# A change to a kernel

A Trainium2 kernel in raw Bass. Each change is traced through the code before it is run; then its result is given, and at the end why.

## The inputs

From the reference program:

~~~python
kernel_name = 'mk_adaln_attn_ffn_d1_seqx_r8_47c608'
~~~

The reference program's inputs, by name, type and shape:

~~~text
x: float32 [64, 32, 512]
itok_Bx16_0_63: int32 [64, 16]
itok_B_207_1644: int32 [64]
itok_B_0_30: int32 [64]
L0_cond_Wq: float32 [4096, 512]
L0_cond_Wk: float32 [1024, 512]
L0_cond_Wv: float32 [1024, 512]
L0_cond_Wo: float32 [512, 4096]
L0_cond_q_norm_w: float32 [128]
L0_cond_k_norm_w: float32 [128]
L0_cond_k_cache: float32 [64, 32, 8, 128]
L0_cond_v_cache: float32 [64, 32, 8, 128]
L0_attn_w_qkv: float32 [6144, 512]
L0_attn_w_dense: float32 [512, 4096]
L0_cond2_weights: float32 [32, 32, 32]
L0_ffn_W_base: float32 [512, 512]
L0_ffn_b_base: float32 [512]
L0_ffn_W_gate: float32 [8, 512]
L0_ffn_A: float32 [8, 16, 512]
L0_ffn_B: float32 [8, 512, 16]
~~~

## The kernel

This version passes the check below. Parts that the changes do not touch are left out, as marked.

~~~python
import math
from contextlib import ExitStack
import numpy as np
import concourse.bass as bass
from concourse import mybir
F32 = mybir.dt.float32
F32R = mybir.dt.float32r
BF16 = mybir.dt.bfloat16
I32 = mybir.dt.int32
ACT = mybir.ActivationFunctionType
ALU = mybir.AluOpType
AX = mybir.AxisListType
B, S, HID = 64, 32, 512
TOK = B * S
P = 128
D, HQ, HK = 128, 32, 8
G = HQ // HK
PAGES, PSIZE, NPP = 64, 32, 16
# ... lines 19 to 21 left out
SEQ = P // S
# ... lines 23 to 28 left out
EPS = 1e-6
# ... lines 30 to 37 left out
def cached_loads(nc, c, scratch):
    k_pool = c["k_pool"][:, :].rearrange("p (a n) -> p a n", a=PAGES)
# ... lines 40 to 44 left out
    def gather_k(pool, b, slot):
        for half in range(2):
# ... lines 47 to 50 left out
            for k in range(NPP // 2):
                m = pool.tensor_copy(k_slots[slot][:, first + k, :], k_pool[:, bass.ds(page[k], 1), :].rearrange("p o n -> p (o n)"))
        m.then_inc(c["k_gathered"], 1)
    c.update(load_q=load_q, load_k_own=load_k_own, gather_k=gather_k)
def stage1(nc, c, a, scratch):
    UN = TILES // 2
    VU = UN
    RU = 2 * UN
    QM = HK * NT * G
    QN = HK * NT
    POOL_PIECES = 8
    with ExitStack() as opened:
        hold = opened.enter_context
        k_pool = c["k_pool"]
        quarter = PAGES // 4 * HK * PSIZE
        x_raw = k_pool[:, 0:quarter].rearrange("p (s k n) -> p s k n", s=2, k=KC)
        rot = k_pool[:, 0:quarter].rearrange("p (z b g s) -> p z b g s", z=2, g=G, s=S)
        rot_rows = k_pool[:, 0:quarter].rearrange("p (z b n) -> p z b n", z=2, n=GS)
        tab_cos = k_pool[:, quarter:quarter + TOK]
        tab_sin = k_pool[:, quarter + TOK:quarter + 2 * TOK]
        sq = k_pool[:, 3 * quarter:4 * quarter].rearrange("p (z g n) -> p z g n", z=2, g=G)
        tab_k = k_pool[:, 2 * quarter:3 * quarter].rearrange("p (t k d) -> p k t d", k=2, d=D)
        early = k_pool[:, 3 * quarter:4 * quarter]
        x_hi = hold(nc.sbuf_tensor("x_hi", [P, KC, TOK], F32R))
        x_lo = hold(nc.sbuf_tensor("x_lo", [P, KC, TOK], F32R))
        early_tiles = c["early_tiles"]
        w_raw, turning, by_cos, by_sin, squares = (early_tiles[k] for k in ("w_raw", "turning", "by_cos", "by_sin", "squares"))
        w_hi = [early_tiles["w_hi0"], hold(nc.sbuf_tensor("w_hi1", [P, KC * 512], F32R))]
        w_lo = [early_tiles["w_lo0"], hold(nc.sbuf_tensor("w_lo1", [P, KC * 512], F32R))]
# ... lines 80 to 86 stand in the diff
        ps_proj = hold(nc.psum_tensor("ps_proj", [P, 2, 2, 512], F32))
        ps_turn = hold(nc.psum_tensor("ps_turn", [P, 2, 2, 512], F32))
        x_loaded = [hold(nc.semaphore(f"x_loaded{k}")) for k in range(2)]
        x_piece = [hold(nc.semaphore(f"x_piece{t}")) for t in range(NT)]
        w_piece = [hold(nc.semaphore(f"w_piece{q}")) for q in range(KC)]
        x_hi_piece = hold(nc.semaphore("x_hi_piece"))
        x_lo_piece = hold(nc.semaphore("x_lo_piece"))
        w_lo_piece = hold(nc.semaphore("w_lo_piece"))
        x_hi_done = hold(nc.semaphore("x_hi_done"))
        x_lo_done = hold(nc.semaphore("x_lo_done"))
        w_loaded = hold(nc.semaphore("w_loaded"))
        w_hi_done = hold(nc.semaphore("w_hi_done"))
        w_lo_done = hold(nc.semaphore("w_lo_done"))
        proj_done = hold(nc.semaphore("proj_done"))
        proj_free = hold(nc.semaphore("proj_free"))
# ... lines 102 to 107 stand in the diff
        turned_done = hold(nc.semaphore("turned_done"))
        store_free = [hold(nc.semaphore(f"store{k}_free")) for k in range(2)]
        v_copied = hold(nc.semaphore("v_copied"))
        eps_set = hold(nc.semaphore("eps_set"))
        const_loaded = hold(nc.semaphore("const_loaded"))
        pos_ready = hold(nc.semaphore("pos_ready"))
        sines = hold(nc.semaphore("sines"))
        tables_done = hold(nc.semaphore("tables_done"))
        ident_step = hold(nc.semaphore("ident_step"))
        own_set = hold(nc.semaphore("own_set"))
        tab_ready = hold(nc.semaphore("tab_ready"))
        tab_turned = hold(nc.semaphore("tab_turned"))
        tab_copied = hold(nc.semaphore("tab_copied"))
        q_done = hold(nc.semaphore("q_done"))
        q_free = hold(nc.semaphore("q_free"))
        q_squared = hold(nc.semaphore("q_squared"))
        q_sin_done = hold(nc.semaphore("q_sin_done"))
        q_rotated = hold(nc.semaphore("q_rotated"))
# ... lines 126 to 129 left out
        q_root_done = hold(nc.semaphore("q_root_done"))
        q_inv_step = hold(nc.semaphore("q_inv_step"))
        q_inv_done = hold(nc.semaphore("q_inv_done"))
        q_scale_done = hold(nc.semaphore("q_scale_done"))
        block = hold(nc.Block())
        angle = turning[:, 0, :].rearrange("p (t f) -> p t f", f=HALF)
        turns = turning[:, 1, :].rearrange("p (t f) -> p t f", f=HALF)
        sin_t = by_cos[:, :].rearrange("p (t f) -> p t f", f=HALF)
        cos_t = by_sin[:, :].rearrange("p (t f) -> p t f", f=HALF)
        key_i = early[:, 0:L].bitcast(I32)
        freq = early[:, 512:512 + HALF]
        half_rows = slice(0, HALF), slice(HALF, D)
        swapped = [turning[:, k // 2, k % 2 * 512:(k % 2 + 1) * 512] for k in range(4)]
        bank = [ps_proj[:, k // 2, k % 2, :] for k in range(4)]
        tab_bank = [ps_turn[:, k // 2, k % 2, :] for k in range(4)]
        sums_rows = turned[:, 0, 0:512]
        wk_row = early[:, 768:896]
        len_i = early[:, 1024:1024 + TILES].bitcast(I32)
# ... lines 148 to 157 stand in the diff
                sp.sem_inc(store_free[k], 16)
                sp.sem_inc(q_store_free[k], 16)
            def load_x(span):
                src = a["xT"][:, span * SPAN:(span + 1) * SPAN].rearrange("(k p) n -> p k n", p=P)
                sp.dma_start(x_raw[:, span % 2, :, :], src).then_inc(x_loaded[span % 2], 16)
            def load_x_piece(t):
                src = a["xT"][:, t * P:(t + 1) * P].rearrange("(k p) n -> p k n", p=P)
                sp.dma_start(x_raw[:, 0, :, t * P:(t + 1) * P], src).then_inc(x_piece[t], 16)
            load_x_piece(0)
            for q in range(KC):
                part = slice(q * 512, (q + 1) * 512)
                sp.dma_start(w_raw[:, part], a["w1"][0][:, part]).then_inc(w_piece[q], 16)
            for t in range(1, NT):
                load_x_piece(t)
            load_x(1)
            sp.dma_start(freq, a["freq"].to_broadcast([P, HALF])).then_inc(const_loaded, 16)
            sp.dma_start(w_cols[:, :], a["qw_cols"]).then_inc(const_loaded, 16)
            sp.dma_start(wk_row, a["kw"].to_broadcast([P, D])).then_inc(const_loaded, 16)
            for s in range(SEQ):
                r = slice(s * S, (s + 1) * S)
                sp.dma_start(len_i[r, :], a["lens_t"][s:s + 1, :].to_broadcast([S, TILES])).then_inc(const_loaded, 16)
                sp.dma_start(c["subj"][r, :], a["subj_t"][s:s + 1, :].to_broadcast([S, TILES])).then_inc(const_loaded, 16)
            sp.dma_start(c["len_all"][:, :], a["lens"].to_broadcast([P, B])).then_inc(const_loaded, 16)
# ... lines 181 to 185 left out
            def load_pool(part, piece, pieces):
                size = quarter // pieces
                first = part * quarter + piece * size
                cols = slice(first, first + size)
                sp.dma_start(k_pool[:, cols], a["kpool"][:, cols]).then_inc(c["pool_loaded"], 16)
            def next_w(blk):
                if isinstance(blk, int) and blk == 0:
                    sp.wait_ge(w_lo_piece, KC)
                else:
                    sp.wait_ge(w_lo_done, blk)
                sp.dma_start(w_raw[:, :], a["w1"][bass.ds(blk + 1, 1)].rearrange("o p n -> p (o n)")).then_inc(w_loaded, 16)
            def store_v(u, half, done):
                sp.wait_ge(v_copied, done)
                for h in range(2):
                    dst = scratch["v_pages"][u * 2:u * 2 + 2, half * 2 + h, :, :, :].rearrange("t q s n -> (q s) t n")
                    src = turned[:, u % 2, :].rearrange("p (t h n) -> p t h n", t=2, h=2)[:, :, h, :]
                    sp.dma_start(dst, src).then_inc(store_free[u % 2], 16)
            def q_block(i, cb):
                blk = i * 2 + cb
                next_w(blk + 1)
                for span in range(NT):
                    sp.wait_ge(q_rotated, blk * (NT * G) + span * G + G + 2)
# ... lines 208 to 220 stand in the diff
                    src = turned[:, u % 2, :].rearrange("p (b n) -> p b n", n=GS)
                    dst = scratch["kT"][b0:b0 + 2 * SEQ, :, cb, :].rearrange("b p n -> p b n")
                    sp.dma_start(dst, src).then_inc(store_free[u % 2], 16)
# ... lines 224 to 232 stand in the diff
            with sp.Fori(0, 4) as i:
                for cb in range(2):
                    q_block(i, cb)
            for cb in range(2):
                k_block(cb)
            sp.wait_ge(rotated, RU + 1)
            for u in range(UN):
                store_v(u, 1, UN + u + 1)
                if u < 4:
                    for k in range(2):
                        load_pool(2, 2 * u + k, POOL_PIECES)
            for k in range(2):
                sp.wait_ge(store_free[k], 16 + 16 * (VU + RU // 2 + UN))
            sp.wait_ge(const_loaded, 16 * (5 + 2 * SEQ))
        @block.gpsimd
        def _(pool):
            pool.memset(c["ident"][:, :], 0.0).then_inc(ident_step, 1)
            for s in range(SEQ):
                pool.wait_ge(ident_step, s + 1)
                pool.iota(c["tok_i"][s * S:(s + 1) * S, :], pattern=[[0, 1]], base=0, channel_multiplier=1).then_inc(ident_step, 1)
            pool.wait_ge(ident_step, SEQ + 1)
            pool.iota(key_i[:, :], pattern=[[1, L]], base=0, channel_multiplier=0).then_inc(ident_step, 1)
            pool.wait_ge(ident_step, SEQ + 2)
            pool.affine_select(out=c["ident"][:, :], in_=c["ident"][:, :], compare_op=ALU.not_equal, fill=1.0,
                               base=0, pattern=[[-1, P]], channel_multiplier=1).then_inc(ident_step, 1)
            pool.memset(ones[:, :], 1.0).then_inc(ident_step, 1)
            pool.sem_inc(q_sums_kept, 1)
            kept = q_sums.rearrange("p (h b) -> p h b", h=HK)
            with pool.Fori(0, 4) as i:
                for cb in range(2):
                    for span in range(NT):
# ... lines 264 to 275 stand in the diff
                pool.wait_ge(q_store_free[k], 16 + 16 * HK * NT // 2)
# ... lines 277 to 282 stand in the diff
        def _(act):
            act.sem_inc(turned_done, 2)
            act.sem_inc(squared, 1)
            def x_high_piece(t):
                toks = slice(t * P, (t + 1) * P)
                act.wait_ge(x_piece[t], 16)
                act.activation(x_hi[:, :, toks], x_raw[:, 0, :, toks], ACT.Copy).then_inc(x_hi_piece, 1)
            def x_high(span):
                toks = slice(span * SPAN, (span + 1) * SPAN)
                act.wait_ge(x_loaded[span % 2], 16 * ((span + 1) // 2))
                act.activation(x_hi[:, :, toks], x_raw[:, span % 2, :, :], ACT.Copy).then_inc(x_hi_done, 1)
            def split(slot, load, q):
                part = slice(q * 512, (q + 1) * 512)
                if isinstance(load, int) and load == 0:
                    act.wait_ge(w_piece[q], 16)
                elif q == 0:
                    act.wait_ge(w_loaded, load * 16)
                act.activation(w_hi[slot][:, part], w_raw[:, part], ACT.Copy).then_inc(w_hi_done, 1)
            def squares_of(r, blk, u):
                act.wait_ge(proj_done, r + VU + 1)
                act.wait_ge(squared, r + 1)
                for t in range(2):
                    for g in range(G):
                        col = (2 * u + t) * G + g
                        m = act.activation(squares[:, t * G + g, :], ps_proj[:, u % 2, t, g * D:(g + 1) * D], ACT.Square,
                                           accum_out=sums[:, bass.ds(blk, 1), col:col + 1].rearrange("p o n -> p (o n)"))
                m.then_inc(squared, 1)
            def root_of(cb, u):
                r = cb * UN + u
                act.wait_ge(squared, r + 2)
                act.activation(root[:, cb * UN + u, :], sums[:, HK + cb, u * 8:(u + 1) * 8], ACT.Sqrt, bias=eps[:, 0:1], scale=1.0 / D).then_inc(root_done, 1)
            def turn_copy(r, half, u):
                act.wait_ge(turn_done, r + 3)
                act.wait_ge(store_free[u % 2], half * 16 + 16)
                for t in range(2):
                    src = ps_turn[:, u % 2, t, :].rearrange("p (g b s) -> p g b s", g=G, b=SEQ)
                    dst = turned[:, u % 2, t * 512:(t + 1) * 512].rearrange("p (b g s) -> p g b s", g=G, b=SEQ)
# ... lines 320 to 339 left out
                    act.wait_ge(q_done, m + 1)
                    act.wait_ge(q_sin_done, m + 1)
                    for to, of in (half_rows, half_rows[::-1]):
                        act.activation(swapped[g][to, :], bank[g][of, :], ACT.Copy)
                    if g == 0:
                        act.wait_ge(q_sums_done, blk * NT + span + 1)
                    act.activation(sq[:, span % 2, g, :], bank[g], ACT.Square).then_inc(q_squared, 1)
                    if j % 2 == 1 and j < 2 * KC:
                        split(cb, blk + 2, j // 2)
            def k_block(cb):
                for u in range(UN):
                    r = cb * UN + u
                    ahead = cb + (u + 2) // UN
                    if not (cb == 1 and u >= UN - 2):
                        squares_of(r + 2, HK + ahead, (u + 2) % UN)
                        root_of(ahead, (u + 2) % UN)
                    if r == 0:
                        act.wait_ge(q_sums_kept, QN + 1)
# ... lines 358 to 366 stand in the diff
            for t in range(1, NT):
                x_high_piece(t)
            x_high(1)
            for u in range(UN):
                if 0 < u < 3:
                    x_high(u + 1)
                if u == 3:
                    act.wait_ge(pos_ready, 1)
                    act.activation(sin_t, angle, ACT.Sin).then_inc(sines, 1)
                    act.activation(cos_t, angle, ACT.Sin, scale=0.5).then_inc(sines, 1)
                v_copy(u, u, u // 2 * 2)
                if 2 <= u < KC + 2:
                    split(1, 1, u - 2)
                if u in (5, 6):
                    tables(u - 5)
            act.wait_ge(eps_set, 1)
            act.wait_ge(tables_done, 1)
            with act.Fori(0, 4) as i:
                for cb in range(2):
# ... lines 386 to 397 stand in the diff
            def step(m):
                steps[0] += 1
                m.then_inc(dve_step, 1)
                dve.wait_ge(dve_step, steps[0])
            def x_low_piece(t):
                toks = slice(t * P, (t + 1) * P)
                dve.wait_ge(x_hi_piece, t + 1)
                dve.tensor_tensor(x_lo[:, :, toks], x_raw[:, 0, :, toks], x_hi[:, :, toks].bitcast(F32), ALU.subtract).then_inc(x_lo_piece, 1)
            def x_low(span):
                toks = slice(span * SPAN, (span + 1) * SPAN)
                dve.wait_ge(x_hi_done, span)
                dve.tensor_tensor(x_lo[:, :, toks], x_raw[:, span % 2, :, :], x_hi[:, :, toks].bitcast(F32), ALU.subtract).then_inc(x_lo_done, 1)
            def split(blk, slot, q):
                part = slice(q * 512, (q + 1) * 512)
                dve.wait_ge(w_hi_done, blk * KC + q + 1)
                m = dve.tensor_tensor(w_lo[slot][:, part], w_raw[:, part], w_hi[slot][:, part].bitcast(F32), ALU.subtract)
                if isinstance(blk, int) and blk == 0:
                    m.then_inc(w_lo_piece, 1)
                elif q == KC - 1:
                    m.then_inc(w_lo_done, 1)
            dve.sem_inc(rotated, 1)
            dve.memset(eps[:, :], EPS).then_inc(eps_set, 1)
# ... lines 420 to 425 left out
            dve.wait_ge(const_loaded, 16 * (5 + 2 * SEQ))
            dve.wait_ge(ident_step, SEQ + 3)
            step(dve.tensor_copy(c["tok_f"][:, :], c["tok_i"][:, :]))
            step(dve.tensor_copy(pos_f, len_i))
            step(dve.tensor_scalar(pos_f, pos_f, c["tok_f"][:, 0:1], None, ALU.add))
            step(dve.tensor_tensor(angle, pos_f.rearrange("p (t o) -> p t o", o=1).to_broadcast([P, TILES, HALF]),
                                   freq.rearrange("p (o f) -> p o f", o=1).to_broadcast([P, TILES, HALF]), ALU.mult))
            magic = 1.5 * 2.0 ** 23
            step(dve.tensor_scalar(turns, angle, 1.0 / (2 * math.pi), magic, ALU.mult, ALU.add))
# ... lines 435 to 438 left out
            for part in (c1, c2, c3):
                step(dve.scalar_tensor_tensor(out=angle, in0=turns, scalar=-part, in1=angle, op0=ALU.mult, op1=ALU.add))
# ... lines 441 to 445 left out
            step(dve.tensor_scalar(c["subj"][:, :], c["subj"][:, :], float(S), c["tok_f"][:, 0:1], ALU.mult, ALU.add))
            step(dve.tensor_copy(c["len_f"][:, :], c["len_all"][:, :]))
            step(dve.tensor_scalar(c["causal"][:, :], c["key_f"][:, 0:S], c["tok_f"][:, 0:1], OUT_OF_REACH, ALU.is_gt, ALU.mult))
            dve.memset(c["own_seq"][:, :], 0.0).then_inc(own_set, 1)
            dve.wait_ge(own_set, 1)
            for s in range(SEQ):
                dve.memset(c["own_seq"][s * S:(s + 1) * S, s:s + 1], 1.0).then_inc(own_set, 1)
            dve.wait_ge(sines, 2)
            step(dve.tensor_tensor(cos_t, cos_t, cos_t, ALU.mult))
            step(dve.tensor_scalar(cos_t, cos_t, -2.0, 1.0, ALU.mult, ALU.add))
            dve.sem_inc(tab_ready, 1)
            for half in range(2):
                cols = slice(half * HALF, (half + 1) * HALF)
                other = slice((1 - half) * HALF, (2 - half) * HALF)
                def w(part):
                    return wk_row[:, part].rearrange("p (o f) -> p o f", o=1).to_broadcast([P, TILES, HALF])
                step(dve.tensor_tensor(tab_k[:, 0, :, cols], cos_t, w(cols), ALU.mult))
                step(dve.tensor_tensor(tab_k[:, 1, :, cols], sin_t, w(other), ALU.mult))
            step(dve.tensor_scalar(tab_k[:, 1, :, 0:HALF], tab_k[:, 1, :, 0:HALF], -1.0, None, ALU.mult))
            step(dve.tensor_scalar(w_cols[0:HALF, 1:2], w_cols[0:HALF, 1:2], -1.0, None, ALU.mult))
            for q in range(KC):
                split(1, 1, q)
            for part, tab in enumerate((tab_cos, tab_sin)):
# ... lines 469 to 491 stand in the diff
                cos4 = by_cos[:, :].rearrange("p (t g d) -> p t g d", t=2, d=D)
                sin4 = by_sin[:, :].rearrange("p (t g d) -> p t g d", t=2, d=D)
                dve.wait_ge(squared, r + 2)
                dve.wait_ge(rotated, r + 1)
                dve.tensor_tensor(cos4, rows4, tab[:, 0, tiles, :].rearrange("p t (o d) -> p t o d", o=1).to_broadcast([P, 2, G, D]), ALU.mult)
                for half in range(2):
                    cols = slice(half * HALF, (half + 1) * HALF)
                    other = slice((1 - half) * HALF, (2 - half) * HALF)
# ... lines 500 to 516 stand in the diff
                    dve.wait_ge(q_root_done, 1)
                    dve.tensor_scalar(q_mean, q_sums, 1.0 / D, EPS, ALU.mult, ALU.add).then_inc(q_inv_step, 1)
                elif k == 1:
                    dve.reciprocal(q_inv, q_root).then_inc(q_inv_step, 1)
                elif k == 2:
                    dve.wait_ge(q_inv_step, 2)
                    dve.tensor_tensor(q_step, q_inv, q_inv, ALU.mult).then_inc(q_inv_step, 1)
                elif k == 3:
                    dve.wait_ge(q_inv_step, 3)
                    dve.tensor_tensor(q_step, q_step, q_mean, ALU.mult).then_inc(q_inv_step, 1)
                elif k == 4:
                    dve.wait_ge(q_inv_step, 4)
                    dve.tensor_scalar(q_step, q_step, 0.5 * SCALE, -1.5 * SCALE, ALU.mult, ALU.add).then_inc(q_inv_step, 1)
                elif k == 5:
                    dve.wait_ge(q_inv_step, 5)
                    dve.tensor_tensor(q_inv, q_step, q_inv, ALU.mult).then_inc(q_inv_done, 1)
            dve.sem_inc(q_sin_done, 4)
            dve.sem_inc(q_rotated, 2)
            def turn_sums(n, slot):
# ... lines 536 to 538 left out
            def q_block(i, cb, first):
                blk = i * 2 + cb
                for j in range(NT * G):
# ... lines 542 to 545 left out
                    dve.wait_ge(q_squared, m + 1)
                    dve.wait_ge(q_rotated, m + 1)
                    dve.tensor_tensor(by_cos[:, cols], bank[g], tab_cos[:, toks], ALU.mult).then_inc(q_free, 1)
                    dve.tensor_tensor(by_sin[:, cols], swapped[g], tab_sin[:, toks], ALU.mult).then_inc(q_sin_done, 1)
                    if j % 2 == 0 and 2 <= j <= 2 * KC:
                        split(blk + 2, cb, j // 2 - 1)
                    if g == G - 1 and not (first and j == G - 1):
                        turn_sums(blk * NT + span - 1, (span - 1) % 2)
                    dve.wait_ge(q_free, m + 1)
                    dve.wait_ge(q_sin_done, m + 5)
                    if g == 0:
                        dve.wait_ge(q_store_free[span % 2], blk * (16 * NT // 2) + 16 * (span // 2) + 16)
                    dve.tensor_tensor(rot[:, span % 2, :, g, :], by_cos[:, cols].rearrange("p (b s) -> p b s", s=S),
                                      by_sin[:, cols].rearrange("p (b s) -> p b s", s=S), ALU.add).then_inc(q_rotated, 1)
            dve.wait_ge(store_free[0], 16 + 16 * VU)
            for cb in range(2):
                q_block(0, cb, cb == 0)
            with dve.Fori(1, 4) as i:
                for cb in range(2):
                    q_block(i, cb, False)
            turn_sums(QN - 1, (QN - 1) % 2)
            dve.wait_ge(q_rotated, QM + 2)
            for cb in range(2):
                for u in range(UN):
# ... lines 570 to 577 stand in the diff
                early = kind == "v" and n < 2
                if u == 0 and not early:
                    pe.wait_ge(w_lo_done, blk)
                if kind == "v" and n < UN:
                    if n >= 2 and u % 2 == 0:
                        pe.wait_ge(x_lo_done, u // 2)
                    if n >= 2:
                        pe.wait_ge(v_copied, n - 1)
                elif kind == "v" and u >= 2:
                    pe.wait_ge(v_copied, n - 1)
                elif kind == "v":
                    pe.wait_ge(proj_free, RU + u - 1)
                elif n < 2:
                    pe.wait_ge(q_free, QM - 2 + 2 * n)
                else:
                    pe.wait_ge(proj_free, n - 1)
                for t in range(2):
                    cols = slice((2 * u + t) * P, (2 * u + t + 1) * P)
# ... lines 596 to 604 left out
            def turn(r, u):
                pe.wait_ge(rotated, r + 2)
# ... lines 607 to 626 left out
            def sum_q(n):
# ... lines 628 to 630 left out
                for g in range(G):
                    p = pe.matmul(ps_turn[g * S:(g + 1) * S, n % 2, 0, :], ones[:, :], sq[:, n % 2, g, :], start=True, stop=True)
# ... lines 633 to 644 left out
            for n in range(UN):
                project("v", n, 0, 0, n)
                if n == 5:
                    pe.wait_ge(ident_step, SEQ + 4)
                if n in (5, 6):
                    turn_table(n - 5)
            for m in range(QM):
# ... lines 652 to 658 left out
            for r in range(RU):
                n = r + 2
                if n < RU:
                    project("k", n, 9 + n // UN, (9 + n // UN) % 2, n % UN)
                else:
                    project("v", UN + n - RU, 11, 1, n - RU)
# ... lines 665 to 667 left out
def stage2(nc, hold, c, a, scratch):
    with ExitStack() as opened:
# ... lines 670 to 683 left out
        o_t = place(nc.sbuf_tensor("o_t", [P, 2, SEQ, GS], F32))
# ... lines 685 to 689 left out
        ps_o = place(nc.psum_tensor("ps_o", [P, SEQ, 512], F32))
# ... lines 691 to 728 left out
        def gpsimd(pool):
# ... lines 730 to 735 left out
            def store_o(b, e):
                pool.wait_ge(o_copied, b * 2 + e + 2)
                pool.sem_inc(pool_passed)
                dst = scratch["oT"][bass.ds(b, 1), :, e * SEQ:(e + 1) * SEQ, :]
# ... lines 740 to 744 left out
            def four_of(i, first, last):
                for j in range(SEQ):
                    b = i * SEQ + j
# ... lines 748 to 753 left out
                    if begun and not (last and j == SEQ - 1):
                        pool.wait_ge(pv_done, b * 2)
                        pool.sem_inc(pool_passed)
                        load_v_own(i + (j + 1) // SEQ, (j + 1) % SEQ, (j + 1) % 2)
# ... lines 758 to 767 left out
        def scalar(act, heads):
            act.sem_inc(o_copied, 1)
            def exps(n, k):
# ... lines 771 to 773 left out
                act.activation(probs[:, k % BUF, :], masked[:, k % 2, :], ACT.Exp, bias=shift[:, k % BUF:k % BUF + 1], scale=-1.0,
                               accum_out=total[:, k % BUF:k % BUF + 1]).then_inc(exp_done, 1)
            def normalise(n, k):
                act.wait_ge(inv_done, n + 1)
                act.activation(probs[:, k % BUF, :], probs[:, k % BUF, :], ACT.Copy, scale=inv[:, k % BUF:k % BUF + 1]).then_inc(w_done, 1)
# ... lines 779 to 802 left out
        def vector(dve):
            def reach_of(b, slot):
                dve.tensor_scalar(reach[:, slot, 0:L], c["key_f"][:, :], c["len_f"][:, bass.ds(b, 1)], OUT_OF_REACH,
                                  ALU.is_ge, ALU.mult).then_inc(reach_done, 1)
                dve.tensor_copy(scale_now[:, slot, :], c["q_scale"][:, bass.ds(b, 1), :].rearrange("p o h -> p (o h)")).then_inc(reach_done, 1)
            def lowest(n, k, b):
# ... lines 809 to 811 left out
                dve.tensor_tensor_reduce(masked[:, k % 2, :], ps_scores[:, k % 2, LOW:LOW + KEYS], reach[:, k // HK, :],
                                         scale_now[:, k // HK, k % HK:k % HK + 1],
                                         3.0e38, ALU.add, ALU.min, shift[:, k % BUF:k % BUF + 1]).then_inc(shift_done, 1)
            def inverse(n, k):
                dve.wait_ge(exp_done, n + 1)
                dve.reciprocal(inv[:, k % BUF:k % BUF + 1], total[:, k % BUF:k % BUF + 1]).then_inc(inv_done, 1)
# ... lines 818 to 841 left out
        def tensor(pe):
            def scores(n, k, b):
# ... lines 844 to 850 left out
                for pages, cols in ((slice(0, SPLIT), slice(LOW, 512)), (slice(SPLIT, NPP + 1), slice(512, LOW + KEYS))):
                    for q in range(SEQ):
                        head = e * SEQ + q
# ... lines 854 to 856 left out
            def values(grp, g, loads, pages):
# ... lines 858 to 864 left out
                for t in pages:
                    for q in range(SEQ):
# ... lines 867 to 886 left out
def over_heads(nc, hold, name, tiles, w_in, heads, result, tokens_first, copies, h_free, bank_ready, seam=False, ready=None, loads=None,
# ... lines 888 to 897 left out
    UN = 2 * NT
# ... lines 899 to 973 left out
    def vector(dve):
        if not seam:
            first_low(dve)
        def groups(i, last):
            for k in range(UN):
# ... lines 979 to 986 left out
                for j in range(4):
# ... lines 988 to 990 left out
                    else:
                        m = dve.tensor_tensor(part, part, ps[k % 2][j], ALU.add)
# ... lines 993 to 1028 left out
def values_of_y(nc, hold, a, scratch, y, y_hi, y_lo, over3, first_w):
    with ExitStack() as opened:
# ... lines 1031 to 1033 left out
        w_raw = place(nc.sbuf_tensor("yv_w_raw", [P, KC, HK * D], F32))
# ... lines 1035 to 1127 left out
def stage4(nc, hold, c, a, scratch, y_hi, y_lo, w_raw, w_loaded, values):
    with ExitStack() as opened:
# ... lines 1130 to 1145 left out
        ps_o = place(nc.psum_tensor("s4_ps_o", [P, SEQ, 4, GS], F32))
# ... lines 1147 to 1159 left out
        UN = 2 * NT
# ... lines 1161 to 1204 left out
        def scalar(act, heads):
# ... lines 1206 to 1218 left out
            def groups(i, last):
                for k in range(UN):
# ... lines 1221 to 1224 left out
                    act.activation(probs[:, :, :], scores[:, :, :], ACT.Exp, scale=SCALE).then_inc(exp_done, 1)
# ... lines 1226 to 1236 left out
                    for q in range(SEQ):
                        m = act.activation(o_t[:, k % 2, q:BS:SEQ, :], ps_o[:, q, :, :], ACT.Copy)
# ... lines 1239 to 1242 left out
        def vector(dve, heads):
            values["all_stored"](dve)
            def over_keys(col):
                return col.rearrange("p (b o) -> p b o", o=1).to_broadcast([P, BS, S])
            def groups(i, last):
                for k in range(UN):
                    n = i * UN + k
                    base = n * STEPS
                    causal = c["causal"][:, :].rearrange("p (o s) -> p o s", o=1).to_broadcast([P, BS, S])
# ... lines 1252 to 1255 left out
                    dve.tensor_tensor(scores[:, :, :], scores[:, :, :], causal, ALU.add).then_inc(soft_step, 1)
# ... lines 1257 to 1261 left out
                    dve.tensor_reduce(total[:, :], probs[:, :, :], AX.X, ALU.add).then_inc(soft_step, 1)
                    dve.wait_ge(soft_step, base + 5)
                    dve.reciprocal(inv[:, :], total[:, :]).then_inc(soft_step, 1)
                    dve.wait_ge(soft_step, base + 6)
                    dve.tensor_tensor(weights[:, :].rearrange("p (b s) -> p b s", s=S), probs[:, :, :], over_keys(inv[:, :]),
                                      ALU.mult).then_inc(soft_step, 1)
# ... lines 1268 to 1276 left out
        def tensor(pe, heads):
# ... lines 1278 to 1288 left out
            def score(n, s):
# ... lines 1290 to 1292 left out
                for r in range(4):
                    for q in range(SEQ):
                        b = r * SEQ + q
# ... lines 1296 to 1302 left out
            def groups(i, last):
                for k in range(UN):
# ... lines 1305 to 1314 left out
                    for j in range(4):
                        for q in range(SEQ):
# ... lines 1317 to 1326 left out
    return dict(sync=sync, scalar=scalar, vector=vector, tensor=tensor, split_high=split_high, split_low=split_low, proj_done=proj_done, soft_step=soft_step, o_free=o_free,
                units=HK * NT, projections=PJ, steps=STEPS)
def stage6(nc, hold, c, a, x2, mixed, f, out, bank_free, units, ps):
    with ExitStack() as opened:
        place = opened.enter_context
        mix_bd, bias, order_i = f["mix_bd"], f["bias"], f["order_i"]
# ... lines 1333 to 1378 left out
        def vector(dve):
            steps = [0]
            def step(m):
                steps[0] += 1
                m.then_inc(step_done, 1)
                dve.wait_ge(step_done, steps[0])
# ... lines 1385 to 1398 left out
            def wide(col):
                return col[:, :].rearrange("p (t o) -> p t o", o=1).to_broadcast([P, TILES, E])
            step(dve.tensor_copy(order[:, :], order_i[:, :]))
            rank = order[:, :].rearrange("p (o e) -> p o e", o=1).to_broadcast([P, TILES, E])
            for k in range(2):
# ... lines 1404 to 1406 left out
                step(dve.tensor_tensor(pick[k][:, :, :], pick[k][:, :, :], rank, ALU.mult))
                step(dve.tensor_reduce(best[3][:, :], pick[k][:, :, :], AX.X, ALU.max))
                step(dve.tensor_tensor(pick[k][:, :, :], rank, wide(best[3]), ALU.is_equal))
                if k == 0:
                    step(dve.scalar_tensor_tensor(out=pick[3][:, :, :], in0=pick[0][:, :, :], scalar=OUT_OF_REACH, in1=logits,
                                                  op0=ALU.mult, op1=ALU.add))
# ... lines 1413 to 1415 left out
            step(dve.tensor_scalar(best[0][:, :], best[2][:, :], 1.0, None, ALU.add))
            step(dve.reciprocal(best[0][:, :], best[0][:, :]))
            step(dve.tensor_tensor(best[1][:, :], best[0][:, :], best[2][:, :], ALU.mult))
            step(dve.tensor_tensor(pick[0][:, :, :], pick[0][:, :, :], wide(best[0]), ALU.mult))
            step(dve.tensor_tensor(pick[1][:, :, :], pick[1][:, :, :], wide(best[1]), ALU.mult))
            step(dve.tensor_tensor(pick[2][:, :, :], pick[0][:, :, :], pick[1][:, :, :], ALU.add))
# ... lines 1422 to 1424 left out
            for part in range(4):
                tiles = slice(part * QUART, (part + 1) * QUART)
                dve.tensor_tensor(hw[:, tiles, :].rearrange("p t (e r) -> p (t e) r", r=R),
                                  gate_h[:, tiles, E:].rearrange("p t (e r) -> p t e r", r=R),
                                  pick[2][:, tiles, :].rearrange("p t (e o) -> p t e o", o=1).to_broadcast([P, QUART, E, R]),
                                  ALU.mult).then_inc(hw_done, 1)
# ... lines 1431 to 1433 left out
            def bias_of(t):
                dve.tensor_tensor(x2[:, t, :], x2[:, t, :], bias[:, :], ALU.add).then_inc(biased, 1)
            bias_of(0)
            bias_of(1)
            for t in range(TILES):
# ... lines 1439 to 1442 left out
                dve.tensor_tensor(done[:, t % 2, :], x2[:, t, :], ps_y[t % 4][:, :], ALU.add).then_inc(added, 1)
# ... lines 1444 to 1498 left out
def build(nc, a, out, scratch):
    with ExitStack() as opened:
        hold = opened.enter_context
# ... lines 1502 to 1507 left out
        own_seq = hold(nc.sbuf_tensor("own_seq", [P, SEQ], F32))
        c = dict(ident=ident, tok_i=tok_i, tok_f=tok_f, subj=subj, table=table, causal=causal, own_seq=own_seq)
        with ExitStack() as parts:
            keep = parts.enter_context
            c.update(k_pool=keep(nc.sbuf_tensor("k_pool", [P, PAGES * HK * PSIZE], F32)),
# ... lines 1513 to 1516 left out
                     q_scale=keep(nc.sbuf_tensor("q_scale", [P, B, HK], F32)),
                     qk_loaded=[keep(nc.semaphore(f"qk_loaded{k}")) for k in range(2)],
                     k_gathered=keep(nc.semaphore("k_gathered")))
            with ExitStack() as early:
                first = early.enter_context
                c["early_tiles"] = dict(
                    w_raw=first(nc.sbuf_tensor("w_raw", [P, KC * 512], F32)),
                    w_hi0=first(nc.sbuf_tensor("w_hi0", [P, KC * 512], F32R)), w_lo0=first(nc.sbuf_tensor("w_lo0", [P, KC * 512], F32R)),
                    turning=first(nc.sbuf_tensor("turning", [P, 2, 1024], F32)),
                    by_cos=first(nc.sbuf_tensor("by_cos", [P, 1024], F32)), by_sin=first(nc.sbuf_tensor("by_sin", [P, 1024], F32)),
                    squares=first(nc.sbuf_tensor("squares", [P, 8, D], BF16)))
# ... lines 1528 to 1545 left out
        with ExitStack() as parts:
# ... lines 1547 to 1566 left out
            f = dict(mix_bd=place(nc.sbuf_tensor("s6_mix_bd", [P, TILES, P], F32)),
# ... lines 1568 to 1571 left out
                     bias=place(nc.sbuf_tensor("s6_bias", [P, HID], F32)),
                     order_i=place(nc.sbuf_tensor("s6_order_i", [P, E], I32)))
# ... lines 1574 to 1596 left out
        with nc.sbuf_tensor("s4_w_raw", [P, KC, 5 * D], F32) as w_raw:
# ... lines 1598 to 1608 left out
        def loads(sp):
# ... lines 1610 to 1612 left out
            sp.dma_start(f["bias"][:, :], a["bias"].to_broadcast([P, HID])).then_inc(f["loaded"], 16)
        def residual_and_mixes(pool):
# ... lines 1615 to 1627 left out
            for s in range(SEQ):
                m = pool.tensor_tensor(f["mix_bd"][:, :, s * S:(s + 1) * S], mix[:, :, :],
                                       c["own_seq"][:, s:s + 1].rearrange("p (o q) -> p o q", o=1).to_broadcast([P, TILES, S]), ALU.mult)
# ... lines 1631 to 1647 left out
        over5 = over_heads(nc, hold, "s5", s5_tiles, a["wd"], scratch["aT"], lambda span, j: x2[:, span * 4 + j, :], tokens_first=True,
                           copies=False, seam=True, ready=x_loaded, loads=loads, hooks=dict(loads=no_loads, highs=high_parts, lows=low_parts),
                           h_free=[(seam["proj_done"], last - NT * seam["projections"]), (seam["proj_done"], last)],
                           bank_ready={(0, 3): (seam["soft_step"], (seam["units"] - 1) * seam["steps"] + 1), (1, 0): (seam["o_free"], seam["units"] + 1)})
# ... lines 1652 to 1690 left out
def kernel(x, itok_Bx16_0_63, itok_B_207_1644, itok_B_0_30, L0_cond_Wq, L0_cond_Wk, L0_cond_Wv, L0_cond_Wo,
# ... lines 1692 to 1698 left out
    wv = np.asarray(L0_cond_Wv).reshape(2, SEQ, D, HID).transpose(1, 0, 2, 3).reshape(HK * D, HID)
# ... lines 1700 to 1702 left out
    arrays = {
# ... lines 1704 to 1711 left out
        "lens_t": laid(np.asarray(itok_B_207_1644).reshape(TILES, SEQ).T),
        "subj_t": laid(np.asarray(itok_B_0_30).reshape(TILES, SEQ).T),
        "kpool": laid(np.asarray(L0_cond_k_cache).transpose(3, 0, 2, 1)).reshape(D, PAGES * HK * PSIZE),
        "vpool": laid(np.asarray(L0_cond_v_cache).reshape(PAGES, PSIZE, 2, SEQ, D).transpose(0, 3, 1, 2, 4)).reshape(PAGES, P, 2 * D),
# ... lines 1716 to 1724 left out
        "bias": laid(L0_ffn_b_base).reshape(1, HID),
# ... lines 1726 to 1729 left out
    scratch = {
# ... lines 1731 to 1733 left out
        "v_pages": nc.dram_tensor("v_pages_scratch", (TILES, SEQ, SEQ, S, 2 * D), F32).ap(),
# ... lines 1735 to 1740 left out
~~~

## The check

Each version is built for the chip and then run in the instruction-level simulator with its race detector on. The run must end, and the outputs must be finite and agree with the reference within bounds. A version can fail by a data race, a semaphore race, a deadlock, NaN or inf, wrong values, a read of memory that it has not written, or a refusal by the build. The simulator fills memory that was never written with NaN and refuses most reads of bytes that still belong to an earlier tile. The race detector takes semaphore waits and drains, with what follows from them, as order. Queue order serves between TensorE's matmuls and transposes, except in the row-tile case below; on another engine it does not order a compute instruction's write after an earlier compute instruction's read, whatever the distance. It also counts as data races, when nothing orders them, two engines on one PSUM bank and 32-partition quadrant, reads included; two matmuls from different row tiles of one tiling mode into one bank and quadrant; and two Pool instructions in which different Q7 cores both read or both write the same 16 partitions, the cores being counted from each operand's start partition. A wait on an engine's compute instruction covers its earlier compute instructions. Most reads of SBUF or PSUM bytes last written under another tensor's name are refused, padding included.

## Change 1, to the kernel above

~~~diff
--- before.py
+++ after.py
@@ -80,7 +80,7 @@
         turned = hold(nc.sbuf_tensor("turned", [P, 2, 1024], F32))
         sums = hold(nc.sbuf_tensor("sums", [P, HK + 2, TILES * G], F32))
         root = hold(nc.sbuf_tensor("root", [P, 2 * UN, 8], F32))
-        nw = hold(nc.sbuf_tensor("nw", [P, 4, 8], F32))
+        nw = hold(nc.sbuf_tensor("nw", [P, 2, 4, 8], F32))
         eps = hold(nc.sbuf_tensor("eps", [P, 1], F32))
         ones = hold(nc.sbuf_tensor("ones", [P, S], F32))
         w_cols = hold(nc.sbuf_tensor("w_cols", [P, 2], F32))
@@ -102,6 +102,7 @@
         squared = hold(nc.semaphore("squared"))
         root_done = hold(nc.semaphore("root_done"))
         dve_step = hold(nc.semaphore("dve_step"))
+        norm_step = hold(nc.semaphore("norm_step"))
         halves_done = hold(nc.semaphore("halves_done"))
         rotated = hold(nc.semaphore("rotated"))
         turn_done = hold(nc.semaphore("turn_done"))
@@ -148,10 +149,8 @@
         pos_f = early[:, 1152:1152 + TILES]
         NQ = HK * TILES * G
         q_sums = sums[:, 0:HK, :].rearrange("p h n -> p (h n)")
-        q_root = k_pool[:, quarter:quarter + NQ]
-        q_mean = k_pool[:, quarter + NQ:quarter + 2 * NQ]
-        q_inv = k_pool[:, quarter + 2 * NQ:quarter + 3 * NQ]
-        q_step = k_pool[:, quarter + 3 * NQ:quarter + 4 * NQ]
+        q_root, q_mean = by_cos[:, 0:NQ], by_cos[:, NQ:2 * NQ]
+        q_inv, q_step = by_sin[:, 0:NQ], by_sin[:, NQ:2 * NQ]
         @block.sync
         def _(sp):
             for k in range(2):
@@ -208,13 +207,11 @@
                     dst = scratch["qT"][span * BS:(span + 1) * BS, :, bass.ds(blk, 1), :].rearrange("b p o n -> p b (o n)")
                     sp.dma_start(dst, rot_rows[:, span % 2, :, :]).then_inc(q_store_free[span % 2], 16)
             def k_block(cb):
-                next_w(9 + cb)
                 if cb == 0:
+                    next_w(9)
                     for k in range(2):
                         sp.wait_ge(q_store_free[k], 16 + 16 * HK * NT // 2)
                     sp.wait_ge(q_sums_done, QN + 2)
-                else:
-                    sp.wait_ge(q_scale_done, SEQ * G)
                 for u in range(UN):
                     b0 = u * 2 * SEQ
                     sp.wait_ge(turned_done, cb * UN + u + 3)
@@ -224,9 +221,10 @@
                     if cb == 0:
                         for k in range(2):
                             load_pool(u // 4 * 3, u % 4 * 2 + k, POOL_PIECES)
-                    elif 1 <= u <= 4:
-                        for k in range(2):
-                            load_pool(1, 2 * u - 2 + k, POOL_PIECES)
+                        if u == 5:
+                            next_w(10)
+                    else:
+                        load_pool(1, u, POOL_PIECES)
             next_w(0)
             for u in range(UN):
                 store_v(u, 0, u + 1)
@@ -264,12 +262,23 @@
                         pool.wait_ge(q_sums_turned, (i * 2 + cb) * NT + span + 1)
                         pool.tensor_copy(kept[:, bass.ds(i * 2 + cb, 1), span * BS:(span + 1) * BS].rearrange("p o b -> p (o b)"),
                                          sums_rows.rearrange("p (b s) -> p b s", s=S)[:, :, 0]).then_inc(q_sums_kept, 1)
-            pool.wait_ge(q_inv_done, 1)
-            inv4 = q_inv.rearrange("p (e h b) -> p h e b", e=2, h=SEQ)
-            scale4 = c["q_scale"][:, :, :].rearrange("p b (e g) -> p g e b", g=G)
-            for g in range(G):
-                for q in range(SEQ):
-                    pool.tensor_copy(scale4[q * S:(q + 1) * S, g, :, :], inv4[g * S:(g + 1) * S, q, :, :]).then_inc(q_scale_done, 1)
+            for r in range(RU):
+                cb, u = r // UN, r % UN
+                now = nw[:, r % 2, :, :]
+                ss, rt = sums[:, HK + cb, u * 8:(u + 1) * 8], root[:, r, :]
+                pool.wait_ge(root_done, r + 1)
+                if r >= 2:
+                    pool.wait_ge(rotated, r)
+                pool.tensor_scalar(now[:, 0, :], ss, 1.0 / D, EPS, ALU.mult, ALU.add).then_inc(norm_step, 1)
+                pool.tensor_tensor(now[:, 1, :], ones[:, 0:8], rt, ALU.divide).then_inc(norm_step, 1)
+                pool.wait_ge(norm_step, r * 6 + 2)
+                pool.tensor_tensor(now[:, 2, :], now[:, 1, :], now[:, 1, :], ALU.mult).then_inc(norm_step, 1)
+                pool.wait_ge(norm_step, r * 6 + 3)
+                pool.tensor_tensor(now[:, 2, :], now[:, 2, :], now[:, 0, :], ALU.mult).then_inc(norm_step, 1)
+                pool.wait_ge(norm_step, r * 6 + 4)
+                pool.tensor_scalar(now[:, 2, :], now[:, 2, :], -0.5, 1.5, ALU.mult, ALU.add).then_inc(norm_step, 1)
+                pool.wait_ge(norm_step, r * 6 + 5)
+                pool.tensor_tensor(now[:, 3, :], now[:, 2, :], now[:, 1, :], ALU.mult).then_inc(norm_step, 1)
             pool.wait_ge(turn_done, RU + 2)
             pool.wait_ge(store_free[0], 16 + 16 * (VU + (RU - UN) // 2 + 1))
             for k in range(2):
@@ -277,6 +286,12 @@
             c["load_q"](pool, 0, 0)
             c["load_k_own"](pool, 0, 0)
             c["load_q"](pool, 1, 1)
+            pool.wait_ge(q_inv_done, 1)
+            inv4 = q_inv.rearrange("p (e h b) -> p h e b", e=2, h=SEQ)
+            scale4 = c["q_scale"][:, :, :].rearrange("p b (e g) -> p g e b", g=G)
+            for g in range(G):
+                for q in range(SEQ):
+                    pool.tensor_copy(scale4[q * S:(q + 1) * S, g, :, :], inv4[g * S:(g + 1) * S, q, :, :]).then_inc(q_scale_done, 1)
             pool.wait_ge(c["pool_loaded"], 16 * 4 * POOL_PIECES)
             c["gather_k"](pool, 0, 0)
         @block.scalar
@@ -358,9 +373,6 @@
                     turn_copy(r, VU + cb * (UN // 2) + u // 2, u)
                     if u < KC:
                         split(cb, 10 + cb, u)
-                    if r == 0:
-                        act.wait_ge(q_rotated, QM + 2)
-                        act.activation(q_root, q_sums, ACT.Sqrt, bias=eps[:, 0:1], scale=1.0 / D).then_inc(q_root_done, 1)
             x_high_piece(0)
             for q in range(KC):
                 split(0, 0, q)
@@ -386,12 +398,14 @@
                     q_block(i, cb)
             for u in range(2):
                 squares_of(u, HK, u)
-            for u in range(2):
                 root_of(0, u)
             for cb in range(2):
                 k_block(cb)
             for u in range(UN):
                 v_copy(VU + RU + u, u, VU + RU // 2 + u // 2 * 2)
+                if u == 1:
+                    act.wait_ge(rotated, RU + 1)
+                    act.activation(q_root, q_sums, ACT.Sqrt, bias=eps[:, 0:1], scale=1.0 / D).then_inc(q_root_done, 1)
         @block.vector
         def _(dve):
             steps = [0]
@@ -469,23 +483,6 @@
                 dve.wait_ge(tab_copied, part + 1)
                 step(dve.tensor_scalar(tab, tab, w_cols[:, part:part + 1], None, ALU.mult))
             dve.sem_inc(tables_done, 1)
-            before = steps[0]
-            def norm(cb, u):
-                k = cb * UN + u
-                m = k * 6 + before
-                ss, rt = sums[:, HK + cb, u * 8:(u + 1) * 8], root[:, cb * UN + u, :]
-                dve.wait_ge(root_done, k + 1)
-                dve.tensor_scalar(nw[:, 0, :], ss, 1.0 / D, EPS, ALU.mult, ALU.add).then_inc(dve_step, 1)
-                dve.reciprocal(nw[:, 1, :], rt).then_inc(dve_step, 1)
-                dve.wait_ge(dve_step, m + 2)
-                dve.tensor_tensor(nw[:, 2, :], nw[:, 1, :], nw[:, 1, :], ALU.mult).then_inc(dve_step, 1)
-                dve.wait_ge(dve_step, m + 3)
-                dve.tensor_tensor(nw[:, 2, :], nw[:, 2, :], nw[:, 0, :], ALU.mult).then_inc(dve_step, 1)
-                dve.wait_ge(dve_step, m + 4)
-                dve.tensor_scalar(nw[:, 2, :], nw[:, 2, :], -0.5, 1.5, ALU.mult, ALU.add).then_inc(dve_step, 1)
-                dve.wait_ge(dve_step, m + 5)
-                dve.tensor_tensor(nw[:, 3, :], nw[:, 2, :], nw[:, 1, :], ALU.mult).then_inc(dve_step, 1)
-                dve.wait_ge(dve_step, m + 6)
             def rotate(r, u, tab, norms):
                 tiles = slice(2 * u, 2 * u + 2)
                 rows4 = ps_proj[:, u % 2, :, :].rearrange("p t (g d) -> p t g d", d=D)
@@ -500,17 +497,16 @@
                     m = dve.tensor_tensor(sin4[:, :, :, cols], rows4[:, :, :, other],
                                           tab[:, 1, tiles, cols].rearrange("p t (o d) -> p t o d", o=1).to_broadcast([P, 2, G, HALF]), ALU.mult)
                 m.then_inc(proj_free, 1)
-                if norms:
-                    norm(*norms)
                 dve.wait_ge(proj_free, r + 1)
                 dve.wait_ge(turn_done, r + 1)
                 m = dve.tensor_tensor(turning[:, u % 2, :], by_cos[:, :], by_sin[:, :], ALU.add)
                 if norms:
                     m.then_inc(halves_done, 1)
                     dve.wait_ge(halves_done, norms[0] * UN + u + 1)
+                    dve.wait_ge(norm_step, (r + 1) * 6)
                     m = dve.tensor_tensor(turning[:, u % 2, :].rearrange("p (h d) -> p h d", d=D),
                                           turning[:, u % 2, :].rearrange("p (h d) -> p h d", d=D),
-                                          nw[:, 3, :].rearrange("p (h o) -> p h o", o=1).to_broadcast([P, 8, D]), ALU.mult)
+                                          nw[:, u % 2, 3, :].rearrange("p (h o) -> p h o", o=1).to_broadcast([P, 8, D]), ALU.mult)
                 m.then_inc(rotated, 1)
             def q_norm(k):
                 if k == 0:
@@ -570,8 +566,8 @@
                     rotate(cb * UN + u, u, tab_k, (cb, u))
                     if 1 <= u <= KC:
                         split(10 + cb, cb, u - 1)
-                    if cb == 0 and 2 <= u:
-                        q_norm(u - 2)
+            for k in range(UN - 2):
+                q_norm(k)
         @block.tensor
         def _(pe):
             def project(kind, n, blk, slot, u):
~~~

### Trace

1. Hunks in order.
- `nw` becomes [P, 2, 4, 8], and a semaphore `norm_step` appears.
- `q_root`/`q_mean` move from `k_pool` to `by_cos`, and `q_inv`/`q_step` to `by_sin`.
- SP's `k_block`: `next_w(9)` runs in cb 0, `next_w(10)` moves to cb 0, u 5. The wait `sp.wait_ge(q_scale_done, SEQ * G)` goes. Part 1 of the pool loads one piece per u in cb 1.
- Pool gains a 16-trip norm loop with six ops each. The 16 `scale4` copies move down to just before the `pool_loaded` wait and `gather_k`.
- ACT: the q `Sqrt` moves to the final `v_copy` loop after `rotated`, and each first `root_of` follows its own `squares_of`.
- DVE: `norm` is removed, `rotate` waits on `norm_step`, and `q_norm` runs after all rotates.

2. Sizes. TOK = 2048, TILES = 16, UN = 8, RU = 16, NQ = 8\*16\*4 = 512. `by_cos` and `by_sin` have 1024 columns, so two views of 512 each fit exactly. `nw` grows by 128 bytes per partition.

3. Are `by_cos`/`by_sin` free when the q statistics use them? ACT waits `rotated >= RU + 1` = 17. `rotated` starts at 1 and rotate r brings it to r+2, so 17 means rotate 15 is done. Its final multiply follows the add that read `by_cos` and `by_sin`. `q_norm(0)` waits `q_root_done` 1, which lies behind that, so `q_mean` and the later `q_inv` writes are ordered too. k runs 0 to 5, all six branches. Step k=1 has no wait of its own, but `q_root` is covered by k=0's wait. `q_sums` was complete at ACT's `q_sums_kept >= QN + 1` at r = 0. The move holds.

4. `norm_step` arithmetic. For r=0 the two first ops bring it to 2, then waits 2, 3, 4, 5 precede ops three to six, giving 6. DVE at r=0 waits (0+1)\*6 = 6. For r=7: waits 44 to 47, DVE waits 48. For r=15: waits 92 to 95, DVE waits 96. Can the next trip's first increment stand in for op six? Every op covers all partitions from 0, so each Q7 core takes them in its own order and completions keep order. The count stands.

5. Reuse of `nw`. Trip r=2 rewrites slot 0 after `rotated >= 2`, which rotate 0 gives. Trip 15 waits 15, given by rotate 13, same slot 1. DVE reads `nw[:, u % 2, 3, :]`, and UN is even, so u%2 equals r%2. Before those reads DVE waited on that trip's sixth op. Trips 0 and 1 write fresh bytes.

6. Operands of the Pool ops. `ss` and `rt` are covered by `root_done >= r + 1`; the root waited on `squared`. `ones[:, 0:8]` was written by Pool's memset with `ident_step`; PE waits `ident_step` SEQ+4 before q work, and `q_sums_turned` and `root_done` lie behind PE. All are SBUF and F32, so no PSUM reaches Pool. Whether Pool accepts `ALU.divide` is something the Trainium skill does not say; it stays a small build risk.

7. Is there a cycle? DVE rotate r needs Pool's trip r, which needs root r, issued by ACT in trip r-2 after `squares_of(r)`, which needs projection r. PE projects n = r at its trip r-2, needing `proj_free >= r-1`, given by rotate r-2 before its norm wait. Pool's trip r needs only rotate r-2. Pool enters the loop after its last kept copy, whose `turn_sums(QN - 1, ...)` DVE issues before its rotates. No cycle forms.

8. `next_w(10)` at cb 0, u 5 waits `w_lo_done >= 10`. DVE's `split(10, 0, 3)` comes after rotate 4, and it does not wait on this SP step. The `w_raw` readers of block 10, ACT then DVE, are done at that count. `w_loaded` 160 was already consumed by ACT before the 176 load is issued. ACT splits block 11 into slot 1 from r = 8, after `turn_copy(8)`; slot 1's last k projection is n = 7, earlier. This closes.

9. Pool loads. Parts 0 and 3 get 8 pieces each in cb 0, part 1 gets u = 0..7 in cb 1, part 2 gets 8 in the last loop: 32 = 4\*8. Part 1 now holds only `tab_cos`/`tab_sin`, last read in the q blocks. The total matches `16 * 4 * POOL_PIECES`.

10. The removed wait. Which orders went with `sp.wait_ge(q_scale_done, SEQ * G)`? Formerly the part 1 loads followed the 16 `scale4` copies, so Pool's `pool_loaded >= 512` also proved the copies complete before `gather_k`. Now the part 1 loads follow `turned_done`, among other waits, and no load waits for `q_scale_done`. The copies still do `.then_inc(q_scale_done, 1)`, but no printed line waits for it.

11. Does anything need that order? The copies read `inv4[g * S:(g + 1) * S, ...]` and write `scale4[q * S:(q + 1) * S, ...]`, 32 partitions from start 0, 32, 64 or 96. Counting cores from the operand's start, g=1 reads partitions 32-47 with core 0, and q=1 writes 32-47 with core 0. `gather_k` does `pool.tensor_copy(k_slots[slot][:, first + k, :], k_pool[:, ...])` over all 128 partitions, where core 2 reads and writes 32-47. Different Q7 cores read, and write, the same 16 partitions in two Pool instructions. The check counts that as a race without a semaphore order. The Trainium skill's GPSIMD reference says consecutive Pool instructions are no barrier between the cores.

12. Among the 16 copies themselves, partitions 32-47 always belong to core 0 and 48-63 to core 1, so they agree. Against the norm ops before them the chain `norm_step` 96, `rotated` 17, `q_root_done`, `q_inv_done` gives order. Only the side after the copies is open. The early iotas show the same care: `pool.wait_ge(ident_step, SEQ + 1)` stands before the full-height `key_i` iota, though no bytes are shared.

13. Could another wait cover it? After the last copy Pool meets `pool_loaded`, fed by SP loads that depend on rotates, not on `q_scale_done`. Lines 47 to 50 inside `gather_k` are left out; `q_scale_done` is local to `stage1` and, as far as printed, not put in `c`, so a helper wait on it looks unlikely.

14. Weighing. Arithmetic, values, buffers and progress all hold. The one open place is the last `scale4` copies beside the first `gather_k` copies, which lost the transitive order through the part 1 loads. The forecast is a data race between Pool instructions on different Q7 cores. The remaining doubts are the unseen `gather_k` lines and `ALU.divide` on Pool.

Verdict before the run: it fails with a data race (chance of passing: 22 in 100).

### Result

The version was refused by the build.

~~~text
AssertionError: tensor_tensor on nc.gpsimd: divide with in0 dt.float32, in1 dt.float32 and out dt.float32 has no Pool-engine datapath: with a floating-point out the Pool engine runs only pow, or add, subtract and mult on floating-point inputs (neuron-cc: NCC_IBIR766 "the Pool engine only supports pow/add/subtract/mult for float TensorTensor", or NCC_IXCG966 / NCC_IXCG083 when in0 is a 32- or 64-bit integer); use nc.vector.tensor_tensor
  line 1734, in kernel: build(nc, a, out, scratch)
  line 1528, in build: stage1(nc, c, a, scratch)
  line 245, in stage1: @block.gpsimd
  line 273, in _: pool.tensor_tensor(now[:, 1, :], ones[:, 0:8], rt, ALU.divide).then_inc(norm_step, 1)
~~~

## Trying a fix

The build refuses `pool.tensor_tensor(now[:, 1, :], ones[:, 0:8], rt, ALU.divide)`: with a floating-point out, Pool's `tensor_tensor` has no divide datapath, only pow, or add, subtract and mult on floating-point inputs. The change set it off by moving `norm` from DVE to Pool and writing `dve.reciprocal` as one over `rt`. To keep all of the norm on Pool, the repair supplies that reciprocal there: `rt` to the power -1, with an exponent tile written before the norm loop. A DVE reciprocal would take part of the norm back. No other printed Pool line divides. Step 11 also names an order that the refusal hid: the `scale4` copies start at partitions 0, 32, 64 and 96, `gather_k` covers all 128, and no printed wait separates them. `q_scale_done` at `SEQ * G` = 16 before `gather_k` restores it.

~~~diff
--- before.py
+++ after.py
@@ -84,4 +84,5 @@
         eps = hold(nc.sbuf_tensor("eps", [P, 1], F32))
         ones = hold(nc.sbuf_tensor("ones", [P, S], F32))
+        minus = hold(nc.sbuf_tensor("minus", [P, 8], F32))
         w_cols = hold(nc.sbuf_tensor("w_cols", [P, 2], F32))
         ps_proj = hold(nc.psum_tensor("ps_proj", [P, 2, 2, 512], F32))
@@ -254,5 +255,7 @@
             pool.affine_select(out=c["ident"][:, :], in_=c["ident"][:, :], compare_op=ALU.not_equal, fill=1.0,
                                base=0, pattern=[[-1, P]], channel_multiplier=1).then_inc(ident_step, 1)
+            pool.memset(minus[:, :], -1.0)
             pool.memset(ones[:, :], 1.0).then_inc(ident_step, 1)
+            pool.wait_ge(ident_step, SEQ + 4)
             pool.sem_inc(q_sums_kept, 1)
             kept = q_sums.rearrange("p (h b) -> p h b", h=HK)
@@ -271,5 +274,5 @@
                     pool.wait_ge(rotated, r)
                 pool.tensor_scalar(now[:, 0, :], ss, 1.0 / D, EPS, ALU.mult, ALU.add).then_inc(norm_step, 1)
-                pool.tensor_tensor(now[:, 1, :], ones[:, 0:8], rt, ALU.divide).then_inc(norm_step, 1)
+                pool.tensor_tensor(now[:, 1, :], rt, minus[:, :], ALU.pow).then_inc(norm_step, 1)
                 pool.wait_ge(norm_step, r * 6 + 2)
                 pool.tensor_tensor(now[:, 2, :], now[:, 1, :], now[:, 1, :], ALU.mult).then_inc(norm_step, 1)
@@ -293,4 +296,5 @@
                 for q in range(SEQ):
                     pool.tensor_copy(scale4[q * S:(q + 1) * S, g, :, :], inv4[g * S:(g + 1) * S, q, :, :]).then_inc(q_scale_done, 1)
+            pool.wait_ge(q_scale_done, SEQ * G)
             pool.wait_ge(c["pool_loaded"], 16 * 4 * POOL_PIECES)
             c["gather_k"](pool, 0, 0)
~~~

The message lists pow among Pool's float operations, and the later Newton step refines its result. The `minus` memset precedes the `ones` memset, so `ident_step` at SEQ + 4 covers it without changing a count; `norm_step` keeps six per trip. The copies' 16 increments satisfy the new wait and order them before the gather. Risks are 32 more bytes per partition, pow support in the simulator, and another hidden fault. A pass is more likely than not. Chance of passing: 74 in 100.

The patched version passed the check.

The run confirms that the build accepts pow on float32 tiles and that the values stay within bounds; nothing was run on a chip. The patch cures the fault for the check and keeps all six norm operations on Pool, at the cost of the tile `minus`. No run tested the `q_scale_done` wait alone, so its need is not proven; lines 47 to 50 inside `gather_k` are left out. That wait keeps the copies behind the early loads and gives up only their freedom to overlap the gather.

## Why change 1 failed

The rule that decides the case is the one in the message: a Pool `tensor_tensor` with a floating-point output runs only pow, or add, subtract and mult on floating-point inputs. The build applies it while the body of `@block.gpsimd` is traced, so no semaphore value or buffer plays a part. Before the change these lines were protected because the Vector engine formed the inverse with `dve.reciprocal(nw[:, 1, :], rt)`.

On a chip. The build refuses this version, so no program exists and nothing reaches a chip.

The trace in hindsight. Step 6 met the deciding line and left it open: whether Pool accepts `ALU.divide` "stays a small build risk". Nothing supported "small". The diff itself was a warning: the removed DVE `norm` used `dve.reciprocal`, and the move to Pool replaced exactly that operation with a divide of `ones[:, 0:8]`, while the other five kept their form. The printed Pool `tensor_tensor` in `residual_and_mixes` uses mult, which supports nothing for divide. Step 14 is false where it says that arithmetic holds and calls the `scale4` copies "the one open place", and the verdict names a data race where the build refused the version. Step 14 should have ranked the divide first, since a refusal by the build precedes any simulated race.

Steps 10 to 13 named a second fault, the `scale4` copies with no printed wait that covers them before `gather_k`. No run showed it or ruled it out: the build refused the failing version, and the patched version adds `pool.wait_ge(q_scale_done, SEQ * G)`, where the kernel before the change had SP wait for the same count ahead of the part 1 loads. The recounts of `norm_step`, the `nw` slots and the 32 pool pieces hold, and the patched version keeps them.

To carry over. When arithmetic moves from the Vector engine to Pool, check each `tensor_tensor` operation with its dtypes against what Pool's `tensor_tensor` runs: by the message, a floating-point output allows only pow, or add, subtract and mult on floating-point inputs. An operation rewritten during the move, such as a reciprocal turned into a divide, needs that check first.
